# A change to a kernel

A Trainium2 kernel in raw Bass. Each change is traced through the code before it is run; then its result is given, and at the end why.

## The inputs

From the reference program:

~~~python
kernel_name = 'mk_gnn_resnorm_d1_gnn_r8_658456'
_drawn_inputs = setup_inputs
def setup_inputs(seed: int=0):
    np.random.seed(seed)
    _w = jnp.asarray
    def _rec_inputs():
        import jax
        import jax.numpy as jnp
        _gk = jax.random.key(seed)
        x = -0.0005121 + 1.001 * jax.random.normal(jax.random.fold_in(_gk, 1), (12500, 64), jnp.float32)
        src = jax.random.randint(jax.random.fold_in(_gk, 2), (400000,), 0, 12500, jnp.int32)
        dst = jnp.minimum((12500 * jax.random.uniform(jax.random.fold_in(_gk, 3), (400000,)) ** 2.0).astype(jnp.int32), 99999)
        _o = jnp.argsort(dst, stable=True)
        src = src[_o]
        dst = dst[_o]
        edge_attr_64 = -9.77346e-05 + 0.999888 * jax.random.normal(jax.random.fold_in(_gk, 12), (400000, 64), jnp.float32)
        return (x, src, dst, edge_attr_64)
    x, src, dst, edge_attr_64 = _rec_inputs()
    def _L0_gnn_setup():
        import jax, jax.numpy as jnp
        import numpy as np
        N_NODES = 6250
        N_EDGES = 100000
        NDIM_IN = 64
        EDIM = 64
        NDIM_OUT = 64
        key = jax.random.key(seed)
        ks = jax.random.split(key, 8)
        def xav(k, shape):
            fan_in, fan_out = (shape[0], shape[-1])
            std = np.sqrt(2.0) * np.sqrt(2.0 / (fan_in + fan_out))
            return jax.random.normal(k, shape, dtype=jnp.float32) * std
        return {'nfeats': jax.random.normal(ks[0], (N_NODES, NDIM_IN), dtype=jnp.float32), 'efeats': jax.random.normal(ks[1], (N_EDGES, EDIM), dtype=jnp.float32), 'W_ne': xav(ks[2], (NDIM_IN + EDIM, NDIM_OUT)), 'W_attn': xav(ks[3], (2 * NDIM_IN + EDIM, 1)), 'b_attn': jnp.zeros((1,), dtype=jnp.float32), 'W_out': xav(ks[4], (NDIM_IN + NDIM_OUT, NDIM_OUT)), 'src': jax.random.randint(ks[5], (N_EDGES,), 0, N_NODES, dtype=jnp.int64 if jax.config.jax_enable_x64 else jnp.int32), 'dst': jax.random.randint(ks[6], (N_EDGES,), 0, N_NODES, dtype=jnp.int64 if jax.config.jax_enable_x64 else jnp.int32)}
    _L0_gnn_all = _L0_gnn_setup()
    _L0_gnn_in = {k: v for k, v in _L0_gnn_all.items() if k in ('W_ne', 'W_attn', 'b_attn', 'W_out')}
    del _L0_gnn_all
    return {'x': x, 'src': src, 'dst': dst, 'edge_attr_64': edge_attr_64, 'L0_gnn_W_ne': _L0_gnn_in['W_ne'], 'L0_gnn_W_attn': _L0_gnn_in['W_attn'], 'L0_gnn_b_attn': _L0_gnn_in['b_attn'], 'L0_gnn_W_out': _L0_gnn_in['W_out']}
def setup_inputs(seed=0):
    import zlib
    import numpy as np
    out = dict(_drawn_inputs(seed))
    spreads = {}
    factors = {}
    for name, (base, spread) in spreads.items():
        noise = np.random.default_rng([zlib.crc32(name.encode()), seed]).standard_normal(out[name].shape)
        drawn = base * np.exp(spread * noise) if base else spread * noise
        out[name] = jnp.asarray(drawn.astype(out[name].dtype))
    for name, factor in factors.items():
        out[name] = (out[name] * factor).astype(out[name].dtype)
    return out
~~~

## The kernel

This version passes the check below. Parts that the changes do not touch are left out, as marked.

~~~python
from contextlib import ExitStack
import concourse.bass as bass
from concourse import mybir
F32 = mybir.dt.float32
I32 = mybir.dt.int32
U32 = mybir.dt.uint32
ALU = mybir.AluOpType
ACT = mybir.ActivationFunctionType
AX = mybir.AxisListType.X
AXY = mybir.AxisListType.XY
P = 128
J = 8
ST = P * J
RING = 10
LAG = 2
LEAD = 3
AHEAD = 3
F = 64
# ... lines 19 to 23 left out
AW = 2 * XW
SLOPE = 0.01
EPS = 1e-5
FAR = 2.0 ** 48
UNSEEN = 1e24
# ... lines 29 to 35 stand in the diff
    NB = -(-N // P)
    NL = N - (NB - 1) * P
    NT = -(-E // ST)
    JL = (E - (NT - 1) * ST) // P
    TURNS = (NT - 1) // RING
    PAIRS = NB // 2
    YT = YS = 7
    TC = -(-NT // P)
    EV = TURNS + (-NB // (RING // 2))
    EVENTS = (TURNS - EV) * RING // 2
    LAST = NB - BACK
# ... lines 47 to 53 stand in the diff
    with ctx:
        def sb(name, shape, dt=F32):
            return ctx.enter_context(nc.sbuf_tensor(name, shape, dt))
        def ps(name, shape, dt=F32):
            return ctx.enter_context(nc.psum_tensor(name, shape, dt))
        def sem(name):
            return ctx.enter_context(nc.semaphore(name))
# ... lines 61 to 63 left out
        ident = sb("ident", [P, P])
        pcol_i = sb("pcol_i", [P, 1], I32)
        pcol = sb("pcol", [P, 1])
        wcol_i = sb("wcol_i", [P, NB + 1], I32)
        wshift = sb("wshift", [P, NB + 1])
# ... lines 69 to 76 left out
        wz = sb("wz", [P, F])
        xt = sb("xt", [P, NB, F])
        y1 = sb("y1", [P, NB + 2, F])
        y0 = y1[:, 2:NB + 2, :]
        acc = sb("acc", [P, (NB + 1) * AW])
        accv = acc[:, :].rearrange("p (b f) -> p b f", f=AW)
# ... lines 83 to 91 left out
        trip = sb("trip", [1, (TURNS + 1) * WIDE], I32)
        turns = trip[:, :].rearrange("a (k w) -> a k w", w=WIDE)
        lowf = sb("lowf", [P, NT, 2])
        nidbias = sb("nidbias", [P, NT])
        half = sb("half", [P, NT, 2])
# ... lines 97 to 101 left out
        prod = sb("prod", [P, J * 2 * F])
        u = sb("u", [P, 2, J])
        um = sb("um", [P, ST])
        e1 = sb("e1", [P, ST])
        zb = sb("zb", [P, ST])
        zT = dbc[:, :, :].bitcast(F32)
        pT = sb("pT", [P, 2, 512])
        nbias = sb("nbias", [P, 1])
# ... lines 110 to 113 left out
        nn = sb("nn", [P, 1])
        ebias = sb("ebias", [P, 3])
        alpha = sb("alpha", [P, 2])
# ... lines 117 to 132 stand in the diff
        order = prod[0:1, NT + 2 * EVENTS:NT + 3 * EVENTS + GROUP + 1]
        final = order[:, 3:3 + EVENTS]
        epsv = sb("epsv", [P, 1])
        junk = sb("junk", [P, 1])
        ends_f = sb("ends_f", [1, 2])
        ends = sb("ends", [1, 2], I32)
        raw = acc[:, :].bitcast(I32)
        dst_t = raw[:, 0:TC * ST].rearrange("p (c e) -> p c e", c=TC)
        psE = ps("psE", [P, ST])
        psS = ps("psS", [P, ST])
        psT = ps("psT", [P, 2, 512])
        psG = ps("psG", [P, 512])
        psM = ps("psM", [P, 512])
        wa_v = psM[:, 0:2 * F].rearrange("p (k f) -> p k f", f=F)
        xT_y = psM[:, P:2 * P]
        y_out = psM[:, 2 * P:3 * P]
        z_out = psM[:, P:P + F]
        zT_ps = psM[:, 3 * P:4 * P]
# ... lines 151 to 163 left out
        out_done = sem("out_done")
# ... lines 165 to 178 left out
        y_ready = sem("y_ready")
        y_copied = sem("y_copied")
# ... lines 181 to 186 left out
        merged = sem("merged")
        node_set = sem("node_set")
        wn0 = sem("wn0")
        prod_done = sem("prod_done")
        cmax_done = sem("cmax_done")
        nbias_done = sem("nbias_done")
        bounds_done = sem("bounds_done")
        nn_done = sem("nn_done")
        ebias_done = sem("ebias_done")
        added = sem("added")
# ... lines 197 to 203 stand in the diff
        z_copied = sem("z_copied")
        z_done = sem("z_done")
        fin_l = sem("fin_l")
# ... lines 207 to 211 left out
        fin_s = sem("fin_s")
        fin_q = sem("fin_q")
        std_ready = sem("std_ready")
# ... lines 215 to 221 stand in the diff
        back_var = sem("back_var")
        back_std = sem("back_std")
        back_rows = sem("back_rows")
# ... lines 225 to 230 left out
        def _(sp):
# ... lines 232 to 234 left out
            def load_ef(t, s):
                sp.dma_start(Ve[:, s, :, :], (ef[bass.ds(t * ST, ST), :]).rearrange("(p j) f -> p j f", j=J)).then_inc(ef_in[s], 16)
            def load_dst(t, r):
                sp.dma_start(dbc[:, r, :], edge_rows(dst, t).rearrange("(a e) -> a e", a=1).broadcast_to((P, ST))).then_inc(d_in[r], 16)
# ... lines 239 to 241 left out
            def spread_scores(n, r):
                sp.wait_ge(u_out, 16 * n + 16)
                sp.dma_start(ubc[:, r, :], scores[r:r + 1, :].broadcast_to((P, ST))).then_inc(u_in[r], 16)
            for s in range(2):
                load_src(s, s)
            sp.dma_start(wa[:, :], w_att.rearrange("a b -> b a").broadcast_to((P, 3 * F))).then_inc(w_in, 16)
# ... lines 248 to 277 left out
            def step(k, s):
                t, n, r = RING * k + s, RING * k + (s - RING + LEAD), (s + LEAD) % 2
                store_scores(n, r)
                load_dst(n, r)
                spread_scores(n, r)
                if not isinstance(k, int) or s + AHEAD < RING:
                    ahead = (s + AHEAD) % RING
                    sp.wait_ge(h_in[ahead], 16 * J * (k + (1 if s + AHEAD >= RING else 0)))
                    load_src(t + AHEAD, ahead)
                sp.wait_ge(v_free[s], freed(s, k))
                load_ef(t, s)
# ... lines 289 to 291 left out
            blocks = [sp.alloc_register(f"block_sp{q}") for q in range(GROUP)]
            def finished(k):
                at = WIDE * (k - 2) + 2 * RING
                sp.load(blocks, trip[0:1, bass.ds(at, GROUP)] if not isinstance(k, int) else trip[0:1, at:at + GROUP])
            def store_rows(k, q):
                m = k - EV - 2
                at = sp.snap(blocks[q], min_val=0, max_val=NB - 3)
# ... lines 299 to 312 left out
            for s in range(RING):
                if s == RING - AHEAD:
                    sp.wait_ge(h_in[0], 16 * J * TURNS)
                    sp.dma_start(srcs[:, 0, 0:JL], src[full * ST:E].rearrange("(p j) -> p j", j=JL).bitcast(U32)).then_inc(idx_in[0], 16)
# ... lines 317 to 320 left out
            for s in range(RING - LEAD):
# ... lines 322 to 327 left out
                if s == 0:
                    sp.wait_ge(v_free[0], TURNS)
                    sp.dma_start(Ve[:, 0, 0:JL, :], ef[full * ST:E, :].rearrange("(p j) f -> p j f", j=JL)).then_inc(ef_in[0], 16)
            sp.wait_ge(u_done, full + 1)
            sp.dma_start(scores[full % 2, 0:JL * P].rearrange("(p j) -> p j", j=JL), u[:, full % 2, 0:JL]).then_inc(u_out, 16)
            sp.wait_ge(dnone_set, 1)
            sp.dma_start(dbc[:, full % 2, 0:JL * P], dst[full * ST:E].rearrange("(a e) -> a e", a=1).broadcast_to((P, JL * P))).then_inc(d_in[full % 2], 16)
# ... lines 335 to 348 stand in the diff
            nc.gpsimd.memset(ident[:, :], 0.0).then_inc(pool_step, 1)
            step += 1
            pool.wait_ge(pool_step, step)
            nc.gpsimd.affine_select(out=ident[:, :], in_=ident[:, :], compare_op=ALU.not_equal, fill=1.0, base=0,
# ... lines 353 to 356 left out
            def gather(s, n):
                for j in range(n):
                    nc.gpsimd.indirect_dma_start(Vx[:, s, j, 1:XW], None, x[:, :],
                                                 bass.IndirectOffsetOnAxis(ap=srcs[:, s, j:j + 1], axis=0)).then_inc(h_in[s], 16)
# ... lines 361 to 380 left out
        def _(act):
# ... lines 382 to 388 left out
            for c, (b, n) in enumerate(chunks):
                last = b + n == NB
# ... lines 391 to 400 left out
            nc.scalar.copy(wneT[:, :], psG[0:F, 0:P]).then_inc(wt_copied, 1)
            act.wait_ge(wz_ready, 1)
            nc.scalar.copy(wz[:, :], psG[:, P:P + F]).then_inc(wz_copied, 1)
# ... lines 404 to 407 left out
            def y_pair(n):
                act.wait_ge(y_ready, n + 2)
                nc.scalar.copy(xsT[:, :], xT_y)
                nc.scalar.copy(y1[:, bass.ds(2 * n, 2), :].rearrange("p b f -> p (b f)"), y_out).then_inc(y_copied, 1)
            def x_pair(n):
                nc.scalar.copy(xs[:, :], xt[:, bass.ds(2 * n, 2), :].rearrange("p b f -> p (b f)")).then_inc(xs_ready, 1)
            act.sem_inc(y_copied, 1)
            g = act.alloc_register("g_act")
            coming = [act.alloc_register(f"coming_count_act{i}") for i in range(RING)]
            act.reg_mov(g, 1)
            def weights_out(i):
                act.wait_ge(turned, g)
                nc.scalar.copy(pT[:, i, :], psT[:, i, :]).then_inc(pt[i], 1)
            def supertile(k, s, ahead):
                t = RING * k + s
                windows = act.snap(coming[s], min_val=1, max_val=NB)
                if ahead:
                    act.wait_ge(d_in[s % 2], 16 * (RING // 2 * k + s // 2) + 16)
                else:
# ... lines 427 to 451 stand in the diff
                    nc.scalar.activation(psE[:, :], um[:, :], ACT.Exp, bias=ebias[:, 1:2], scale=SLOPE)
# ... lines 453 to 466 stand in the diff
            act.wait_ge(trip_in, 32)
            act.wait_ge(node_set, 1)
            with act.Fori(0, YT) as k:
                counts(k)
                for s in range(RING):
                    if s < YS:
                        x_pair(YS * k + s)
                    supertile(k, s, True)
                    if s < YS:
                        y_pair(YS * k + s)
# ... lines 477 to 522 stand in the diff
            def step(ins):
                steps[0] += 1
                ins.then_inc(dve_step, 1)
                dve.wait_ge(dve_step, steps[0])
            nc.vector.memset(wo_xx[:, :], 0.0).then_inc(wo_cleared, 1)
            nc.vector.memset(xt[:, NB - 1, :], 0.0).then_inc(xpad, 1)
# ... lines 529 to 544 left out
            nc.vector.memset(acc[:, TC * ST:], 0.0).then_inc(acc_cleared, 1)
# ... lines 546 to 574 left out
            def edge_product(s):
                for k, rows in enumerate((Vx[:, s, :, 1:XW], Ve[:, s, :, :])):
                    last = nc.vector.tensor_tensor(prod[:, k * J * F:(k + 1) * J * F].rearrange("p (j f) -> p j f", f=F), rows,
# ... lines 578 to 588 left out
            nc.vector.memset(acc[:, 0:TC * ST], 0.0).then_inc(acc_cleared, 1)
            dve.wait_ge(consts, 2)
            step(nc.vector.tensor_copy(pcol[:, :], pcol_i[:, :]))
            step(nc.vector.tensor_copy(wshift[:, :], wcol_i[:, :]))
            step(nc.vector.tensor_scalar(wshift[:, :], wshift[:, :], -P * FAR, None, ALU.mult))
            dve.wait_ge(lowf_in, 16)
            step(nc.vector.tensor_scalar(half[:, :, 1], lowf[:, :, 1], pcol[:, 0:1], None, ALU.is_gt))
# ... lines 596 to 603 stand in the diff
            nc.vector.memset(psE[:, :], 0.0)
            step(nc.vector.memset(zb[:, :], 0.0))
            step(nc.vector.memset(psT[:, :, :], 0.0))
            dve.sem_inc(turned, 1)
            dve.sem_inc(e_done, 1)
            dve.sem_inc(alpha_done, 1)
            dve.sem_inc(prod_done, 2)
            dve.sem_inc(z_done, 1)
            dve.sem_inc(z_turned, 1)
            dve.sem_inc(fin_r, 1)
            dve.sem_inc(z_copied, 1)
            for q in range(GROUP):
                dve.sem_inc(rows_out[q], 32)
            dve.wait_ge(acc_cleared, 2)
            dve.sem_inc(node_set, 1)
# ... lines 619 to 624 left out
            coming_block = [dve.alloc_register(f"coming_block{i}") for i in range(RING)]
            coming_count = [dve.alloc_register(f"coming_count{i}") for i in range(RING)]
# ... lines 627 to 664 left out
            def prepare(f):
                b = bass.ds(f, 1)
                dve.wait_ge(z_turned, fp)
                dve.wait_ge(fin_r, fe)
                dve.wait_ge(rescaled, settled)
                nc.vector.tensor_scalar(fl[:, 0:1], accv[:, b, 0], TINY, None, ALU.max).then_inc(fin_l, 1)
                dve.wait_ge(fin_l, fp)
                nc.vector.reciprocal(fl[:, 0:1], fl[:, 0:1]).then_inc(fin_rl, 1)
                dve.wait_ge(fin_rl, fp)
                nc.vector.tensor_scalar(zs[:, :], accv[:, b, 1:1 + 2 * F].rearrange("p b f -> p (b f)"), fl[:, 0:1], None, ALU.mult).then_inc(zs_ready, 1)
                dve.reg_add(fp, fp, 1)
            def finish_block(f, q, product):
                b = bass.ds(f, 1)
                dve.wait_ge(z_done, product)
                nc.vector.tensor_tensor(zs[:, 0:F], z_out, y0[:, b, :].rearrange("p b f -> p (b f)"), ALU.add).then_inc(fin_y, 1)
                dve.wait_ge(fin_y, fe)
                nc.vector.scalar_tensor_tensor(fout[:, q, :], zs[:, 0:F], 0.0, xt[:, b, :].rearrange("p b f -> p (b f)"), ALU.max, ALU.add).then_inc(fin_r, 1)
                dve.reg_add(fe, fe, 1)
            def fold(q, n):
                squares = prod[:, 0:n * F].rearrange("p (b f) -> p b f", f=F)
                dve.wait_ge(fin_r, fe)
                nc.vector.tensor_reduce(fm[:, q:q + n], fout[:, q:q + n, :], AX, ALU.add).then_inc(fin_m, 1)
                dve.wait_ge(fin_m, ff)
                nc.vector.scalar_tensor_tensor(ro[:, q:q + n, :], fm[:, q:q + n].unsqueeze(2).broadcast_to((P, n, F)), -1.0 / F, fout[:, q:q + n, :], ALU.mult, ALU.add).then_inc(fin_c, 1)
                dve.wait_ge(fin_c, ff)
                nc.vector.tensor_tensor(squares, ro[:, q:q + n, :], ro[:, q:q + n, :], ALU.mult).then_inc(fin_s, 1)
                dve.wait_ge(fin_s, ff)
                nc.vector.tensor_reduce(fv[:, q:q + n], squares, AX, ALU.add).then_inc(fin_q, 1)
# ... lines 693 to 699 stand in the diff
                nc.vector.reciprocal(rs[:, q:q + n], fs[:, q:q + n]).then_inc(rs_ready, 1)
                dve.wait_ge(rs_ready, fd)
                nc.vector.tensor_tensor(ro[:, q:q + n, :], ro[:, q:q + n, :], rs[:, q:q + n].unsqueeze(2).broadcast_to((P, n, F)), ALU.mult).then_inc(scaled, 1)
                dve.reg_add(fd, fd, 1)
            def fold_group(k):
# ... lines 705 to 714 stand in the diff
                d = 1
                while d < NT:
                    step(nc.vector.tensor_tensor(firsts[:, 0:NT - d], firsts[:, 0:NT - d], firsts[:, d:NT], ALU.min))
                    d *= 2
                step(nc.vector.memset(ones[:, :], 1.0))
                step(nc.vector.memset(order[:, :], 0.0))
                step(nc.vector.tensor_scalar(reach[:, :], firsts[:, RING * EV:RING * EV + 2 * EVENTS:2], float(NB - 3), None, ALU.min))
# ... lines 722 to 730 stand in the diff
                t = RING * k + s
                s2, k2 = (s + 2) % RING, k + (s + 2) // RING
                r = s % 2
                dve.reg_mov(block_of[0], coming_block[s])
                dve.reg_mov(tile_of[0], t)
                dve.reg_mov(scored, 16 * (RING // 2 * k + s // 2) + 16)
# ... lines 737 to 745 stand in the diff
                                            half[:, ts, :].rearrange("p a k -> p (a k)").unsqueeze(2).broadcast_to((P, 2, 3)), ALU.mult).then_inc(wn0, 1)
                    dve.wait_ge(wn0, g)
                    nc.vector.tensor_tensor(wnode[:, :], picked[:, 0, :], picked[:, 1, :], ALU.add)
# ... lines 749 to 751 left out
                    nc.vector.tensor_tensor_reduce(out=um[:, :], in0=ubc[:, r, :], in1=psS[:, :], scale=1.0, scalar=-3e38,
                                                   op0=ALU.subtract, op1=ALU.max, accum_out=cmax[:, :]).then_inc(cmax_done, 1)
                    dve.wait_ge(cmax_done, g)
                    nc.vector.scalar_tensor_tensor(bounds[:, :], slopes[:, :], cmax[:, 0:1], wnode[:, :], ALU.mult, ALU.add).then_inc(bounds_done, 1)
                    dve.wait_ge(bounds_done, g)
                    nc.vector.tensor_reduce(nn[:, :], bounds[:, :], AX, ALU.min).then_inc(nn_done, 1)
                    dve.wait_ge(nn_done, g)
                    nc.vector.scalar_tensor_tensor(node[:, bass.ds(b, 2), 2], keep[:, ts, :].rearrange("p a k -> p (a k)"), nn[:, 0:1], node[:, bass.ds(b, 2), 2],
# ... lines 760 to 777 stand in the diff
                    dve.wait_ge(std_ready, k - EV + 1)
                    scale(0, GROUP)
                if finishing and s % 2 == 0:
# ... lines 781 to 787 stand in the diff
                    dve.wait_ge(ef_in[s2], 16 * k2 + 16)
                    if not isinstance(t, int):
                        dve.reg_mov(produced, t + 3)
                    dve.wait_ge(h_in[s2], 16 * J * k2 + 16 * (J if left != 2 else JL))
                    if y_steps is not None:
                        dve.wait_ge(y_ready, y_steps + 1)
                    edge_product(s2).then_inc(prod_done, 1)
                    dve.wait_ge(prod_done, done)
                    edge_score(r).then_inc(u_done, 1)
                    dve.wait_ge(u_done, done)
            def counts(k, more=()):
                n = 2 * RING + len(more)
                dve.load([r for pair in zip(coming_block, coming_count) for r in pair] + list(more),
                         trip[0:1, bass.ds(WIDE * k, n)] if not isinstance(k, int) else trip[0:1, WIDE * k:WIDE * k + n])
# ... lines 802 to 805 left out
            with dve.Fori(YT, EV) as k:
                counts(k)
                for s in range(RING):
                    supertile(k, s, RING, PAIRS + 1 if s == 0 else None)
            tabulate()
            with dve.Fori(EV, TURNS - 1) as k:
                counts(k, finish)
                for s in range(RING):
                    supertile(k, s, RING, None, True)
# ... lines 815 to 866 stand in the diff
            pe.wait_ge(w_in, 16 * 6)
            nc.tensor.transpose(psG[0:F, 0:P], wne[:, :], ident[:, :]).then_inc(wt_ready, 1)
            pe.wait_ge(wt_copied, 1)
            nc.tensor.matmul(psG[:, P:P + F], wneT[:, :], wo_z[:, :], start=True, stop=True).then_inc(wz_ready, 1)
            def y_turn():
                nc.tensor.transpose(xT_y, xs[:, :], ident[:, :])
            def y_multiply():
                return nc.tensor.matmul(y_out, xsT[:, :], wo_xx[:, :], start=True, stop=True)
            def y_pair(n):
                pe.wait_ge(xs_ready, n + 1)
                pe.wait_ge(y_copied, n + 1)
                y_turn()
                y_multiply().then_inc(y_ready, 1)
            g = pe.alloc_register("g_pe")
            coming = [pe.alloc_register(f"coming_pe{i}") for i in range(RING)]
            pe.reg_mov(g, 2)
            pe.sem_inc(y_ready, 1)
            def turn(i, n):
                for j in range(4 * i, min(n, 4 * i + 4)):
                    last = nc.tensor.transpose(psT[:, i, (j - 4 * i) * P:(j - 4 * i + 1) * P],
                                               e1[:, 0:n * P].rearrange("q (p j) -> q j p", j=n)[:, j, :], ident[:, :])
                return last
            def multiply(i, s, n):
                for j in range(4 * i, min(n, 4 * i + 4)):
                    last = nc.tensor.matmul(psG[:, 0:AW], pT[:, i, (j - 4 * i) * P:(j - 4 * i + 1) * P],
# ... lines 892 to 894 left out
            def counts(k):
                pe.load(coming, trip[0:1, bass.ds(WIDE * k, 2 * RING)].rearrange("a (t k) -> a t k", k=2)[:, :, 1])
            def window(s, n):
# ... lines 898 to 900 left out
                pe.wait_ge(merged, g)
# ... lines 902 to 904 left out
                multiply(1, s, n)
                pe.reg_add(g, g, 1)
            def z_multiply():
# ... lines 908 to 929 stand in the diff
                counts(k)
                for s in range(RING):
                    if s < YS:
                        pe.wait_ge(prod_done, RING * k + s + 3)
                        y_pair(YS * k + s)
                    supertile(RING * k + s, s, True)
            pe.wait_ge(y_copied, PAIRS + 1)
            pe.wait_ge(prod_done, RING * YT + 2)
            y_multiply().then_inc(y_ready, 1)
            with pe.Fori(YT, EV) as k:
# ... lines 940 to 965 stand in the diff
    import numpy as _np
    import concourse.bacc as _bacc
    from concourse import mybir as _mybir
# ... lines 969 to 981 left out
~~~

## The check

Each version is built for the chip and then run in the instruction-level simulator with its race detector on. The run must end, and the outputs must be finite and agree with the reference within bounds. A version can fail by a data race, a semaphore race, a deadlock, NaN or inf, wrong values, a read of memory that it has not written, or a refusal by the build. The simulator fills memory that was never written with NaN and refuses most reads of bytes that still belong to an earlier tile.

## Change 1, to the kernel above

~~~diff
--- before.py
+++ after.py
@@ -29,7 +29,7 @@
 KEEP = 1e30
 TINY = 1e-30
 CB = 14
-BACK = 6
+BACK = 4
 WIDE = 28
 def graph_attention(nc, x, src, dst, ef, w_ne, w_att, b_att, w_out, out):
     N, E = x.shape[0], src.shape[0]
@@ -47,7 +47,7 @@
     GROUP = RING // 2
     assert NT + 3 * EVENTS + GROUP + 1 <= J * 2 * F and 2 * RING + GROUP + 2 < WIDE
     assert TURNS * RING == NT - 1 and JL * P + (NT - 1) * ST == E and 4 < JL < J
-    assert E >= ST and 4 < BACK <= 8 and 0 < LAST and TURNS > EV + 2 and EV > YT + 1
+    assert E >= ST and 3 <= BACK <= 4 and 0 < LAST and TURNS > EV + 2 and EV > YT + 1
     assert YT * YS == PAIRS and 2 * PAIRS == NB and YS <= RING and YT < TURNS - 1
     chunks = [(b, min(CB, NB - b)) for b in range(0, NB, CB)]
     ctx = ExitStack()
@@ -117,16 +117,17 @@
         picked = sb("picked", [P, 2, 3])
         zs = sb("zs", [P, P])
         zTs = sb("zTs", [P, P])
-        fl = sb("fl", [P, BACK])
-        fm = sb("fm", [P, BACK])
-        fv = sb("fv", [P, BACK])
-        fs = sb("fs", [P, BACK])
-        rs = sb("rs", [P, BACK])
+        z4 = um[:, 0:BACK * 2 * F]
+        y4 = zb[:, 0:BACK * F]
+        r4 = zb[:, BACK * F:2 * BACK * F]
+        c4 = e1[:, 0:BACK * F]
+        fl = sb("fl", [P, GROUP])
+        fm = sb("fm", [P, GROUP])
+        fv = sb("fv", [P, GROUP])
+        fs = sb("fs", [P, GROUP])
+        rs = sb("rs", [P, GROUP])
         ro = sb("ro", [P, GROUP, F])
-        fy = prod[:, 0:BACK * F]
-        fr = prod[:, BACK * F:2 * BACK * F]
         fout = sb("fout", [P, GROUP, F])
-        nidlast = sb("nidlast", [P, 1])
         firsts = prod[0:1, 0:NT]
         ones = prod[0:1, NT:NT + EVENTS]
         reach = prod[0:1, NT + EVENTS:NT + 2 * EVENTS]
@@ -197,7 +198,6 @@
         rescaled = sem("rescaled")
         alpha_done = sem("alpha_done")
         u_done = sem("u_done")
-        all_merged = sem("all_merged")
         table = sem("table")
         zs_ready = sem("zs_ready")
         z_turned = sem("z_turned")
@@ -215,7 +215,15 @@
         rs_ready = sem("rs_ready")
         scaled = sem("scaled")
         rows_out = [sem(f"rows_out{q}") for q in range(GROUP)]
-        late_out = sem("late_out")
+        back_l = sem("back_l")
+        back_rl = sem("back_rl")
+        back_ready = sem("back_ready")
+        back_y = sem("back_y")
+        back_r = sem("back_r")
+        back_m = sem("back_m")
+        back_c = sem("back_c")
+        back_s = sem("back_s")
+        back_rs = sem("back_rs")
         back_turned = sem("back_turned")
         back_copied = sem("back_copied")
         back_done = sem("back_done")
@@ -335,14 +343,23 @@
             sp.dma_start(dbc[:, full % 2, JL * P:ST], dnone[:, :]).then_inc(d_in[full % 2], 16)
             spread_scores(full, full % 2)
             finished(TURNS + 1)
-            for q in range(GROUP - 1):
+            for q in range(GROUP):
                 store_rows(TURNS + 1, q)
             for q in range(GROUP):
-                sp.wait_ge(rows_out[q], 16 * (TURNS - EV) + (32 if q < GROUP - 1 else 16))
-            sp.wait_ge(back_rows, 1)
-            sp.dma_start(out[LAST * P:(NB - 1) * P, :].rearrange("(b p) f -> p b f", p=P), y0[:, LAST:NB - 1, :]).then_inc(out_done, 16)
-            sp.dma_start(out[(NB - 1) * P:N, :], y0[0:NL, NB - 1, :]).then_inc(out_done, 16)
-            sp.wait_ge(out_done, 32)
+                sp.wait_ge(rows_out[q], 16 * (TURNS - EV) + 32)
+            at_sp, rounds_sp, ready_sp, stored_sp = (sp.alloc_register(n) for n in ("at_sp", "rounds_sp", "ready_sp", "stored_sp"))
+            sp.load([at_sp, rounds_sp], ends[0:1, 0:2])
+            sp.reg_mov(ready_sp, 1)
+            sp.reg_mov(stored_sp, 32)
+            with sp.Fori(0, rounds_sp):
+                at = sp.snap(at_sp, min_val=0, max_val=LAST)
+                sp.wait_ge(back_rows, ready_sp)
+                sp.dma_start(out[bass.ds(at * P, (BACK - 1) * P), :].rearrange("(b p) f -> p b f", p=P), c4[:, 0:(BACK - 1) * F].rearrange("p (b f) -> p b f", f=F)).then_inc(out_done, 16)
+                sp.dma_start(out[(NB - 1) * P:N, :], c4[0:NL, (BACK - 1) * F:BACK * F]).then_inc(out_done, 16)
+                sp.wait_ge(out_done, stored_sp)
+                sp.reg_add(at_sp, at_sp, 1)
+                sp.reg_add(ready_sp, ready_sp, 1)
+                sp.reg_add(stored_sp, stored_sp, 32)
         @block.gpsimd
         def _(pool):
             step = 0
@@ -427,25 +444,11 @@
                     act.wait_ge(d_in[s % 2], 16 * (t // 2) + 32)
                 with act.Fori(0, windows) as w:
                     act.wait_ge(lowf_in, 16)
-                    if ahead:
-                        nc.scalar.activation(nbias[:, :], nidbias[:, bass.ds(t, 1)], ACT.Identity, bias=wshift[:, bass.ds(w, 1)]).then_inc(nbias_done, 1)
-                    else:
-                        here = act.snap(at_block, min_val=0, max_val=NB - 1)
-                        nc.scalar.activation(nbias[:, :], nidlast[:, :], ACT.Identity, bias=wshift[:, bass.ds(here, 1)]).then_inc(nbias_done, 1)
+                    nc.scalar.activation(nbias[:, :], nidbias[:, bass.ds(t, 1)], ACT.Identity, bias=wshift[:, bass.ds(w, 1)]).then_inc(nbias_done, 1)
                     act.wait_ge(nbias_done, g)
                     nc.scalar.activation(psS[:, :], dbc[:, s % 2, :], ACT.Square, bias=nbias[:, 0:1], scale=FAR).then_inc(sq_done, 1)
                     weights_out(0)
                     weights_out(1)
-                    if not ahead:
-                        act.wait_ge(z_turned, late)
-                        nc.scalar.copy(zTs[:, :], zT_ps).then_inc(z_copied, 1)
-                        for q in range(GROUP - 1):
-                            act.wait_ge(rows_out[q], 16 * (TURNS - EV) + 32)
-                        act.wait_ge(scaled, late_rows)
-                        rows = act.snap(of_block, min_val=0, max_val=NB - 3)
-                        act.dma_start(out[bass.ds(rows * P, P), :], ro[:, GROUP - 1, :]).then_inc(late_out, 16)
-                        act.reg_add(late_rows, late_rows, 1)
-                        act.reg_add(sent, sent, 16)
                     act.wait_ge(nn_done, g)
                     nc.scalar.activation(ebias[:, :], wnode[:, :], ACT.Identity, bias=nn[:, 0:1], scale=-1.0).then_inc(ebias_done, 1)
                     act.wait_ge(ebias_done, g)
@@ -453,14 +456,6 @@
                     nc.scalar.activation(zb[:, :], um[:, :], ACT.Exp, bias=ebias[:, 0:1]).then_inc(e_done, 1)
                     act.wait_ge(rescaled, g)
                     nc.scalar.activation(alpha[:, :], half[:, bass.ds(t, 1), :].rearrange("p a k -> p (a k)"), ACT.Exp, scale=ebias[:, 2:3]).then_inc(alpha_done, 1)
-                    if not ahead:
-                        act.reg_add(of_block, at_block, -BACK)
-                        act.reg_alu(of_block, of_block, 0, ALU.max)
-                        act.reg_add(at_block, at_block, 1)
-                        act.wait_ge(fin_q, late_var)
-                        nc.scalar.activation(fs[:, GROUP - 1:GROUP], fv[:, GROUP - 1:GROUP], ACT.Sqrt, bias=epsv[:, 0:1], scale=1.0 / F).then_inc(std_ready, 1)
-                        act.reg_add(late_var, late_var, 1)
-                        act.reg_add(late, late, 1)
                     act.reg_add(g, g, 1)
             def counts(k):
                 act.load(coming, trip[0:1, bass.ds(WIDE * k, 2 * RING)].rearrange("a (t k) -> a t k", k=2)[:, :, 1])
@@ -477,46 +472,50 @@
             def deviations(n, q, m):
                 act.wait_ge(fin_q, n)
                 nc.scalar.activation(fs[:, q:q + m], fv[:, q:q + m], ACT.Sqrt, bias=epsv[:, 0:1], scale=1.0 / F).then_inc(std_ready, 1)
-                nc.scalar.activation(junk[:, :], epsv[:, :], ACT.Exp)
             with act.Fori(YT, EV) as k:
                 counts(k)
                 for s in range(RING):
                     supertile(k, s, True)
-            with act.Fori(EV, TURNS) as k:
+            act.wait_ge(y_ready, PAIRS + 2)
+            nc.scalar.copy(y1[:, NB:NB + 2, :].rearrange("p b f -> p (b f)"), y_out).then_inc(y_copied, 1)
+            def z_copy(k, q):
+                act.wait_ge(z_turned, GROUP * (k - EV) + q + 2)
+                nc.scalar.copy(zTs[:, :], zT_ps).then_inc(z_copied, 1)
+            with act.Fori(EV, TURNS - 1) as k:
                 counts(k)
                 for s in range(RING):
                     supertile(k, s, True)
                     if s % 2:
-                        act.wait_ge(z_turned, GROUP * (k - EV) + s // 2 + 2)
-                        nc.scalar.copy(zTs[:, :], zT_ps).then_inc(z_copied, 1)
+                        z_copy(k, s // 2)
                     if s == 1:
                         deviations(k - EV + 1, 0, GROUP)
-            act.wait_ge(z_done, EVENTS + 1)
-            act.wait_ge(y_ready, PAIRS + 2)
-            nc.scalar.copy(y1[:, NB:NB + 2, :].rearrange("p b f -> p (b f)"), y_out).then_inc(y_copied, 1)
+                        nc.scalar.activation(junk[:, :], epsv[:, :], ACT.Exp)
+            counts(TURNS - 1)
+            for s in range(RING):
+                supertile(TURNS - 1, s, True)
+                if s % 2 and s // 2 < GROUP - 2:
+                    z_copy(TURNS - 1, s // 2)
+                if s == 1:
+                    deviations(TURNS - EV, 0, GROUP)
+                    nc.scalar.activation(junk[:, :], epsv[:, :], ACT.Exp)
+            act.load(coming[0:1], trip[0:1, WIDE * TURNS + 1:WIDE * TURNS + 2])
+            rounds, halves, round_act = (act.alloc_register(n) for n in ("rounds_act", "halves_act", "round_act"))
+            act.wait_ge(table, 1)
+            act.load([rounds], ends[0:1, 1:2])
+            act.reg_mov(halves, 1)
+            act.reg_mov(round_act, 1)
+            supertile(TURNS, 0, False)
             deviations(TURNS - EV + 1, 0, GROUP)
-            at_block, late, late_rows, late_var, of_block, sent = (act.alloc_register(n) for n in ("at_block", "late_act", "late_rows", "late_var", "of_block_act", "sent"))
-            act.reg_mov(sent, 16)
-            act.wait_ge(table, 1)
-            act.load([at_block, coming[0]], ends[0:1, 0:2])
-            act.load([of_block], trip[0:1, WIDE * (TURNS - 1) + 2 * RING + GROUP - 1:WIDE * (TURNS - 1) + 2 * RING + GROUP])
-            act.reg_mov(late, EVENTS + 2)
-            act.reg_mov(late_rows, TURNS - EV + 2)
-            act.reg_mov(late_var, TURNS - EV + 2)
-            act.wait_ge(rows_out[GROUP - 1], 16 * (TURNS - EV) + 16)
-            supertile(TURNS, 0, False)
             weights_out(0)
             weights_out(1)
-            act.wait_ge(scaled, late_rows)
-            rows = act.snap(of_block, min_val=0, max_val=NB - 3)
-            act.dma_start(out[bass.ds(rows * P, P), :], ro[:, GROUP - 1, :]).then_inc(late_out, 16)
-            act.reg_add(sent, sent, 16)
-            act.wait_ge(back_turned, 1)
-            nc.scalar.copy(pT[:, 0, :], psT[:, 0, :])
-            nc.scalar.copy(pT[:, 1, 0:(BACK - 4) * P], psT[:, 1, 0:(BACK - 4) * P]).then_inc(back_copied, 1)
-            act.wait_ge(late_out, sent)
-            act.wait_ge(back_var, 1)
-            nc.scalar.activation(fs[:, :], fv[:, :], ACT.Sqrt, bias=epsv[:, 0:1], scale=1.0 / F).then_inc(back_std, 1)
+            with act.Fori(0, rounds):
+                for i in range(2):
+                    act.wait_ge(back_turned, halves)
+                    nc.scalar.copy(pT[:, i, 0:2 * P], psT[:, i, 0:2 * P]).then_inc(back_copied, 1)
+                    act.reg_add(halves, halves, 1)
+                act.wait_ge(back_var, round_act)
+                nc.scalar.activation(fs[:, 0:BACK], fv[:, 0:BACK], ACT.Sqrt, bias=epsv[:, 0:1], scale=1.0 / F).then_inc(back_std, 1)
+                act.reg_add(round_act, round_act, 1)
         @block.vector
         def _(dve):
             steps = [0]
@@ -596,8 +595,6 @@
             step(nc.vector.tensor_scalar(half[:, :, 0], half[:, :, 1], -1.0, 1.0, ALU.mult, ALU.add))
             step(nc.vector.scalar_tensor_tensor(nidbias[:, :], half[:, :, 1], float(P), lowf[:, :, 0], ALU.mult, ALU.add))
             step(nc.vector.tensor_scalar(nidbias[:, :], nidbias[:, :], pcol[:, 0:1], -FAR, ALU.add, ALU.mult))
-            step(nc.vector.tensor_scalar(nidlast[:, :], half[:, NT - 1:NT, 1], float(P), pcol[:, 0:1], ALU.mult, ALU.add))
-            step(nc.vector.tensor_scalar(nidlast[:, :], nidlast[:, :], -FAR, None, ALU.mult))
             step(nc.vector.tensor_scalar(keep[:, :, :], half[:, :, :], -KEEP, KEEP, ALU.mult, ALU.add))
             dve.wait_ge(wz_copied, 1)
             nc.vector.memset(psG[:, :], 0.0)
@@ -693,7 +690,7 @@
                 dve.reg_add(ff, ff, 1)
             def finish_one(k, q):
                 dve.wait_ge(y_ready, PAIRS + 2)
-                dve.wait_ge(y_copied, PAIRS + 1)
+                dve.wait_ge(y_copied, PAIRS + 2)
                 dve.wait_ge(z_turned, fp)
                 finish_block(dve.snap(finish[q], min_val=0, max_val=NB - 3), q, fe)
             def scale(q, n):
@@ -705,10 +702,6 @@
                 for q in range(GROUP):
                     dve.wait_ge(rows_out[q], 16 * (k - EV + 1))
                 fold(0, GROUP)
-            def scale_late():
-                dve.wait_ge(std_ready, late_std)
-                scale(GROUP - 1, 1)
-                dve.reg_add(late_std, late_std, 1)
             def tabulate():
                 step(nc.vector.tensor_copy(firsts[:, 0:NT - 1].rearrange("a (k t) -> a k t", t=RING), turns[:, 0:TURNS, 0:2 * RING:2]))
                 step(nc.vector.tensor_copy(firsts[:, NT - 1:NT], turns[:, TURNS, 0:1]))
@@ -722,9 +715,8 @@
                 step(nc.vector.tensor_tensor_scan(final[:, :], ones[:, :], reach[:, :], 0.0, ALU.add, ALU.min))
                 for j in range(GROUP + 2):
                     step(nc.vector.tensor_copy(turns[:, EV:TURNS, 2 * RING + j], order[:, j:j + EVENTS:GROUP]))
-                step(nc.vector.tensor_copy(ends_f[:, 1:2], turns[:, TURNS, 0:1]))
-                step(nc.vector.tensor_scalar(ends_f[:, 0:1], final[:, EVENTS - 3:EVENTS - 2], float(BACK - 2), ends_f[:, 1:2], ALU.add, ALU.min))
-                step(nc.vector.tensor_scalar(ends_f[:, 1:2], ends_f[:, 0:1], -1.0, float(NB), ALU.mult, ALU.add))
+                step(nc.vector.tensor_scalar(ends_f[:, 0:1], final[:, EVENTS - 3:EVENTS - 2], float(LAST), None, ALU.min))
+                step(nc.vector.tensor_scalar(ends_f[:, 1:2], ends_f[:, 0:1], -1.0, float(LAST + 1), ALU.mult, ALU.add))
                 step(nc.vector.tensor_copy(ends[:, :], ends_f[:, :]))
                 dve.sem_inc(table, 1)
             def supertile(k, s, left, y_steps=None, finishing=False):
@@ -737,9 +729,6 @@
                 with dve.Fori(0, coming_count[s]):
                     b, tb, bb, bb1 = offsets()
                     ts = bass.ds(t, 1)
-                    if left == 0:
-                        prepare(dve.snap(of_block, min_val=0, max_val=LAST - 1))
-                        scale_late()
                     weigh()
                     dve.wait_ge(node_set, g)
                     nc.vector.tensor_tensor(picked[:, :, :], node[:, bass.ds(b, 2), :],
@@ -760,18 +749,9 @@
                                                    ALU.add, ALU.min).then_inc(node_set, 1)
                     merge_both(tb, bb)
                     rescale(bb1)
-                    if left == 0 or finishing and s % 2 == 1:
+                    if finishing and s % 2 == 1:
                         dve.reg_mov(settled, g)
                     pass_on()
-                    if left == 0:
-                        finish_block(dve.snap(of_block, min_val=0, max_val=LAST - 1), GROUP - 1, product)
-                        dve.wait_ge(late_out, late)
-                        fold(GROUP - 1, 1)
-                        dve.reg_add(late, late, 16)
-                        dve.reg_add(product, product, 1)
-                        dve.reg_add(at_block, at_block, 1)
-                        dve.reg_add(of_block, at_block, -BACK)
-                        dve.reg_alu(of_block, of_block, 0, ALU.max)
                 if finishing and s == 0:
                     fold_group(k)
                 if finishing and s == 3:
@@ -781,7 +761,7 @@
                     finish_one(k, s // 2)
                 if finishing and s == 0:
                     dve.wait_ge(fin_q, k - EV + 1)
-                if finishing and s % 2 == 1:
+                if finishing and s % 2 == 1 and (left == RING or s // 2 < GROUP - 2):
                     prepare(dve.snap(finish[s // 2 + 2], min_val=0, max_val=NB - 3))
                 if left >= 2:
                     done = t + 3 if isinstance(t, int) else produced
@@ -815,52 +795,60 @@
             counts(TURNS - 1, finish)
             for s in range(RING):
                 supertile(TURNS - 1, s, RING - s, None, True)
-            dve.sem_inc(prod_done, 1)
-            dve.wait_ge(y_copied, PAIRS + 2)
+            dve.load([coming_block[0], coming_count[0]], trip[0:1, WIDE * TURNS:WIDE * TURNS + 2])
+            supertile(TURNS, 0, 0)
+            at_dve, rounds_dve, round_dve, before_dve = (dve.alloc_register(n) for n in ("at_dve", "rounds_dve", "round_dve", "before_dve"))
+            dve.load([at_dve, rounds_dve], ends[0:1, 0:2])
+            dve.reg_mov(round_dve, 1)
             fold_group(TURNS)
-            dve.wait_ge(std_ready, TURNS - EV + 1)
-            scale(0, GROUP - 1)
-            at_block, of_block, late, late_std, product = (dve.alloc_register(n) for n in ("at_block_dve", "of_block_dve", "late_dve", "late_std", "product"))
-            dve.load([coming_block[0], coming_count[0]], ends[0:1, 0:2])
-            dve.sem_inc(late_out, 16)
-            dve.reg_mov(late, 32)
-            dve.reg_mov(late_std, TURNS - EV + 1)
-            dve.reg_mov(product, EVENTS + 2)
-            dve.reg_mov(at_block, coming_block[0])
-            dve.reg_add(of_block, at_block, -BACK)
-            dve.reg_alu(of_block, of_block, 0, ALU.max)
-            supertile(TURNS, 0, 0)
             b, tb, bb, bb1 = offsets()
             weigh()
             dve.wait_ge(alpha_done, g)
             merge_both(tb, bb)
             rescale(bb1)
+            dve.wait_ge(std_ready, TURNS - EV + 1)
+            scale(0, GROUP)
             dve.wait_ge(rescaled, g)
             pass_on()
             b, tb, bb, bb1 = offsets()
             merge_both(tb, bb)
-            dve.wait_ge(added, g)
-            dve.wait_ge(merged, g)
-            dve.sem_inc(all_merged, 1)
-            scale_late()
-            rows = y0[:, LAST:NB, :]
-            def wide(a):
-                return a[:, :].rearrange("p (b f) -> p b f", f=F)
-            def spread(a):
-                return a[:, :].unsqueeze(2).broadcast_to((P, BACK, F))
-            step(nc.vector.tensor_scalar(fl[:, :], accv[:, LAST:NB, 0], TINY, None, ALU.max))
-            step(nc.vector.reciprocal(fl[:, :], fl[:, :]))
-            dve.wait_ge(back_done, 1)
-            step(nc.vector.tensor_tensor(wide(fy), psE[:, 0:BACK * F].rearrange("p (b f) -> p b f", f=F), spread(fl), ALU.mult))
-            step(nc.vector.tensor_tensor(wide(fy), wide(fy), rows, ALU.add))
-            step(nc.vector.scalar_tensor_tensor(wide(fr), wide(fy), 0.0, xt[:, LAST:NB, :], ALU.max, ALU.add))
-            step(nc.vector.tensor_reduce(fm[:, :], wide(fr), AX, ALU.add))
-            step(nc.vector.scalar_tensor_tensor(rows, spread(fm), -1.0 / F, wide(fr), ALU.mult, ALU.add))
-            step(nc.vector.tensor_tensor(wide(fy), rows, rows, ALU.mult))
-            nc.vector.tensor_reduce(fv[:, :], wide(fy), AX, ALU.add).then_inc(back_var, 1)
-            dve.wait_ge(back_std, 1)
-            step(nc.vector.reciprocal(rs[:, :], fs[:, :]))
-            nc.vector.tensor_tensor(rows, rows, spread(rs), ALU.mult).then_inc(back_rows, 1)
+            def wide(a, n=F):
+                return a.rearrange("p (b f) -> p b f", f=n)
+            def spread(a, n=F):
+                return a.unsqueeze(2).broadcast_to((P, BACK, n))
+            with dve.Fori(0, rounds_dve):
+                dve.wait_ge(added, g)
+                dve.wait_ge(merged, g)
+                blocks = bass.ds(dve.snap(at_dve, min_val=0, max_val=LAST), BACK)
+                nc.vector.tensor_scalar(fl[:, 0:BACK], accv[:, blocks, 0], TINY, None, ALU.max).then_inc(back_l, 1)
+                dve.wait_ge(back_l, round_dve)
+                nc.vector.reciprocal(fl[:, 0:BACK], fl[:, 0:BACK]).then_inc(back_rl, 1)
+                dve.wait_ge(back_rl, round_dve)
+                nc.vector.tensor_tensor(wide(z4, 2 * F), accv[:, blocks, 1:1 + 2 * F], spread(fl[:, 0:BACK], 2 * F), ALU.mult).then_inc(back_ready, 1)
+                dve.wait_ge(back_done, round_dve)
+                nc.vector.tensor_tensor(wide(y4), wide(psE[:, 0:BACK * F]), y0[:, blocks, :], ALU.add).then_inc(back_y, 1)
+                dve.wait_ge(back_y, round_dve)
+                nc.vector.scalar_tensor_tensor(wide(r4), wide(y4), 0.0, xt[:, blocks, :], ALU.max, ALU.add).then_inc(back_r, 1)
+                dve.wait_ge(back_r, round_dve)
+                nc.vector.tensor_reduce(fm[:, 0:BACK], wide(r4), AX, ALU.add).then_inc(back_m, 1)
+                dve.wait_ge(back_m, round_dve)
+                nc.vector.scalar_tensor_tensor(wide(c4), spread(fm[:, 0:BACK]), -1.0 / F, wide(r4), ALU.mult, ALU.add).then_inc(back_c, 1)
+                dve.wait_ge(back_c, round_dve)
+                nc.vector.tensor_tensor(y4, c4, c4, ALU.mult).then_inc(back_s, 1)
+                dve.wait_ge(back_s, round_dve)
+                nc.vector.tensor_reduce(fv[:, 0:BACK], wide(y4), AX, ALU.add).then_inc(back_var, 1)
+                dve.wait_ge(back_std, round_dve)
+                nc.vector.reciprocal(rs[:, 0:BACK], fs[:, 0:BACK]).then_inc(back_rs, 1)
+                dve.wait_ge(back_rs, round_dve)
+                nc.vector.tensor_tensor(wide(c4), wide(c4), spread(rs[:, 0:BACK]), ALU.mult).then_inc(back_rows, 1)
+                dve.reg_add(before_dve, round_dve, round_dve)
+                dve.reg_add(before_dve, before_dve, before_dve)
+                dve.reg_add(before_dve, before_dve, before_dve)
+                dve.reg_add(before_dve, before_dve, before_dve)
+                dve.reg_add(before_dve, before_dve, before_dve)
+                dve.wait_ge(out_done, before_dve)
+                dve.reg_add(round_dve, round_dve, 1)
+                dve.reg_add(at_dve, at_dve, 1)
         @block.tensor
         def _(pe):
             pe.wait_ge(pool_step, 2)
@@ -908,22 +896,17 @@
                 return nc.tensor.matmul(z_out, zTs[:, :], wz[:, :], start=True, stop=True)
             def z_turn():
                 return nc.tensor.transpose(zT_ps, zs[:, :], ident[:, :])
-            def z_step(k, q):
+            def z_step(k, q, more=True):
                 pe.wait_ge(prod_done, RING * k + 2 * q + 4)
                 pe.wait_ge(z_copied, GROUP * (k - EV) + q + 1)
                 z_multiply().then_inc(z_done, 1)
-                pe.wait_ge(zs_ready, GROUP * (k - EV) + q + 1)
-                z_turn().then_inc(z_turned, 1)
+                if more:
+                    pe.wait_ge(zs_ready, GROUP * (k - EV) + q + 1)
+                    z_turn().then_inc(z_turned, 1)
             def supertile(t, s, ahead):
                 with pe.Fori(0, coming[s]):
-                    if not ahead:
-                        pe.wait_ge(zs_ready, late)
-                        z_turn().then_inc(z_turned, 1)
-                        pe.reg_add(late, late, 1)
-                        pe.wait_ge(z_copied, late)
-                        z_multiply().then_inc(z_done, 1)
                     window(s, J if ahead else JL)
-                if not isinstance(t, int):
+                if ahead:
                     pe.sem_inc(v_free[(s - 1) % RING], 1)
             pe.wait_ge(trip_in, 32)
             with pe.Fori(0, YT) as k:
@@ -940,26 +923,38 @@
                 counts(k)
                 for s in range(RING):
                     supertile(RING * k + s, s, True)
-            with pe.Fori(EV, TURNS) as k:
+            with pe.Fori(EV, TURNS - 1) as k:
                 counts(k)
                 for s in range(RING):
                     if s % 2:
                         z_step(k, s // 2)
                     supertile(RING * k + s, s, True)
-            late = pe.alloc_register("late_pe")
+            counts(TURNS - 1)
+            for s in range(RING):
+                if s % 2 and s // 2 < GROUP - 1:
+                    z_step(TURNS - 1, s // 2, s // 2 < GROUP - 2)
+                supertile(RING * (TURNS - 1) + s, s, True)
+            round_pe, rounds_pe, half_pe = (pe.alloc_register(n) for n in ("round_pe", "rounds_pe", "half_pe"))
+            pe.load(coming[0:1], trip[0:1, WIDE * TURNS + 1:WIDE * TURNS + 2])
             pe.wait_ge(table, 1)
-            pe.load(coming[0:1], ends[0:1, 1:2])
-            pe.reg_mov(late, EVENTS + 1)
+            pe.load([rounds_pe], ends[0:1, 1:2])
+            pe.reg_mov(round_pe, 1)
+            pe.reg_mov(half_pe, 1)
             supertile(NT - 1, 0, False)
             nc.tensor.transpose(psT[:, 0, 0:P], ident[:, :], ident[:, :]).then_inc(turned, 1)
-            pe.wait_ge(all_merged, 1)
-            for j in range(BACK):
-                last = nc.tensor.transpose(psT[:, j // 4, (j % 4) * P:(j % 4 + 1) * P], accv[:, LAST + j, 1:1 + 2 * F], ident[:, :])
-            last.then_inc(back_turned, 1)
-            pe.wait_ge(back_copied, 1)
-            for j in range(BACK):
-                last = nc.tensor.matmul(psE[:, j * F:(j + 1) * F], pT[:, j // 4, (j % 4) * P:(j % 4 + 1) * P], wz[:, :], start=True, stop=True)
-            last.then_inc(back_done, 1)
+            with pe.Fori(0, rounds_pe):
+                pe.wait_ge(back_ready, round_pe)
+                for j in range(BACK):
+                    last = nc.tensor.transpose(psT[:, j // 2, (j % 2) * P:(j % 2 + 1) * P], z4[:, j * P:(j + 1) * P], ident[:, :])
+                    if j % 2 or j == BACK - 1:
+                        last.then_inc(back_turned, 1)
+                for j in range(BACK):
+                    if j % 2 == 0:
+                        pe.wait_ge(back_copied, half_pe)
+                        pe.reg_add(half_pe, half_pe, 1)
+                    last = nc.tensor.matmul(psE[:, j * F:(j + 1) * F], pT[:, j // 2, (j % 2) * P:(j % 2 + 1) * P], wz[:, :], start=True, stop=True)
+                last.then_inc(back_done, 1)
+                pe.reg_add(round_pe, round_pe, 1)
 _INS = ['x', 'src', 'dst', 'edge_attr_64', 'L0_gnn_W_ne', 'L0_gnn_W_attn', 'L0_gnn_b_attn', 'L0_gnn_W_out']
 _OUTS = [((12500, 64), 'float32')]
 def kernel(**inputs):
~~~

### Trace

**Step 1, the hunks.**
- `BACK` 6→4; assert changed.
- `z4` aliases `um`; `y4`, `r4` alias `zb`; `c4` aliases `e1`. `fl..rs` get width GROUP. `fy`, `fr`, `nidlast`, `all_merged`, `late_out` go; nine `back_*` semaphores come.
- SP stores all five `ro` slots, then loops over rounds storing `c4`.
- ACT: the late-window code goes, the y copy moves before turn EV, the last turn is unrolled, and a rounds loop copies `psT` to `pT`.
- DVE: `finish_one` waits `y_copied` PAIRS+2; `ends` is recomputed; the last supertile is ordinary; a rounds loop follows.
- PE: `z_step` gains `more`, the last turn is unrolled, and a rounds loop works in `psT` and `psE`.

**Step 2, constants.** N=12500: NB=98, NL=84. NT=391, JL=5, TURNS=39, PAIRS=49, EV=19, EVENTS=100, LAST=94. Asserts: 391+300+6=697 ≤ 1024; 3<=4<=4; 39>21. All hold. `z4` is 512 wide in a 1024 buffer, `y4` and `r4` fill 0:512 of `zb`, `c4` is 256 of `e1`.

**Step 3, are all blocks stored?** `order` is three zeros and then `final`. Turns hold `order[5(k-EV)+j]`, so the last `finish_one` takes order[99]=final[96]. The scan adds 1 and takes the minimum with `reach`, so final[97] ≤ final[96]+1. `at = min(final[97], 94)` leaves no gap. Rounds = 95-at, at least 1. Each stores blocks at..at+2 and writes `c4` slot 3 to rows 12416..12499. For at<94 that slot is another block, but the last round (at=94) has slot 3 = block 97. Each round's stores are waited with `out_done, stored_sp`, so the overwrite is ordered. Upper row 94*128+384=12416, within bounds. A block may be finished twice: `prepare` and the rounds only read `accv`, so an earlier finish does not spoil the later one.

**Step 4, z pipeline in the last turn.** Events e=5(k-EV)+q. DVE prepares 95 in turns 19..37, then q=0,1,2 (`s // 2 < GROUP - 2`): 98. PE turns 95+3, so `z_turned`=99. ACT copies 95+3, so `z_copied`=99; PE at q=3 waits 5*19+4=99. PE multiplies 95+4, so `z_done`=100. The last `finish_one` is event 99 and uses multiply 98, the one at q=3. `prod_done` at q=3 needs 380+6+4=390, which DVE gives at t=387 (t+3). The removed `dve.sem_inc(prod_done, 1)` served q=4, now not issued. The starting values of `fp` and `fe` are left out; a start of 1 fits each count.

**Step 5, moved y copy.** `y_ready`: 1+49+1=51=PAIRS+2, reached by PE before turn YT's loop. `y_copied`: 1+49+1=51, so `finish_one` cannot block for ever. Could the ACT read of `psM` collide with PE's first `z_step`? That waits `prod_done` ≥ 194, incremented by DVE at the end of supertile 191, whose score step consumes `psS` from ACT's supertile 191, later in ACT's FIFO than the y copy. DVE's first read of `z_out` waits `y_copied` itself. No collision, and the removed wait on `z_done` protected only the old place.

**Step 6, last supertile.** ACT, DVE and PE load the count from trip row TURNS column 1, formerly not read in the shown code. The fill of `trip` is left out; `turns[:, TURNS, 0:1]` was already read and the tensor has that row. `nidbias[:, 390]` comes from a whole-tensor operation over `lowf` and `half`, so an unwritten column would already be a bad read. `wshift` with w=0.. gives the ordinary window shift. `v_free`: `if ahead` makes the unrolled last turn increment; `v_free[0]` gets one per turn at s=1, 39 in all, which is SP's wait `v_free[0], TURNS`.

**Step 7, tail deadlock?** ACT now waits `fin_q` ≥ 21 before the last `weights_out`. DVE's `fold_group(39)` comes right after its supertile loop, before the tail `weigh` and merges, and needs `rows_out` ≥ 336 = 32+19*16. SP's stores for turns 21..39 give 19, and turn 39's lie in partly hidden SP lines that the old `fold_group(39)` needed as well. `std_ready` reaches 20+1=21 before `scale(0, GROUP)`. Then `scaled` lets SP store turn 40: 32+320=352=16*20+32. No cycle.

**Step 8, first-round aliases.** `um` is last read by ACT's exponentials; the second increments `e_done`, and the DVE tail also waits `alpha_done`, later in that FIFO. `zb` is read by DVE's tail weigh, whose result passes through PE before the last merge. `e1` is read by PE turns preceding the products merged last. `added` and `merged` are waited before `accv` is read. PE's `psT` writes wait `back_ready`, after those merges; its last multiplies need ACT's tail copies, though the `pt` wait is in left-out lines. `psE` is written by PE after ACT's and DVE's uses, by the same chain.

**Step 9, rounds.** Round 1: `back_turned` 1,2; `halves` 1,2; `back_copied` 1,2; `half_pe` 1,2. Round 2: 3,4 on each. PE writes `psT` bank 0 for j=0,1 and bank 1 for j=2,3, so ACT's copy of half 0 is in another bank than PE's next writes. `pT` is rewritten only after `back_turned`, which follows earlier matmuls in PE order. Four matmuls with `start=True` share one `psE` bank, but each is a complete group in its own columns; the Trainium skill's PSUM page says `first_mm` clears bits, not data, so nothing is lost. `psE` is next written after the next `back_ready`. Each DVE dependency has its own wait: `back_l`, `back_rl`, `back_done`, `back_y`, `back_r`, `back_m`, `back_c`, `back_s`, `back_std`, `back_rs`.

**Step 10, is `c4` overwritten while stored?** `before_dve` is 2r then doubled four times: 32r. Two stores give 32 per round, so `out_done ≥ 32r` is the full count for both DMAs. The skill's DMA page says only the full count means landed; neither DMA of round r+1 is issued before SP's own wait, so no increments mix. SP loads `ends` behind its earlier `rows_out` wait, which follows from `scaled`, after `tabulate` on DVE.

**Step 11, operands.** `accv[:, blocks, 1:129]` is [128,4,128] against a broadcast of equal shape; 94+4=98 stays inside `y0`, `xt` and `accv`. Only one input of the `y4` add is in PSUM. Every buffer here starts at partition 0. PE writes only PSUM.

**Step 12, weighing.** No fault found. The riskiest new access is reuse of `e1`, `zb` and `um` in rounds, closed by `dve.wait_ge(out_done, before_dve)` between rounds and the `added`/`merged` waits before the first. What remains open is the hidden fill of trip's last count and the hidden window lines. The forecast is that the version passes.

Verdict before the run: it passes the check (chance of passing: 81 in 100).

### Result

The version failed with a data race.

~~~text
PsumBankConflict: PSUM bank conflict (core 0): Activation READ(psM) and the earlier DVE READ(psM) both use PSUM bank 7, partitions 0-31, and nothing orders them: the earlier instruction is DVE instruction #2731 and engine Activation is only synchronized with DVE instructions through #2729.
Prior Instruction I-6164 : DVE TensorTensor out=[dt.float32@prod_set+512:[[1024, 128], [1, 512]]] in=[dt.float32@V_set+1600:[[11018, 128], [1, 512]], dt.float32@psM_set+64:[[512, 128], [0, 8], [1, 64]]] op=AluOpType.mult  update:S[prod_done]++1
Current Instruction I-2800 : ACT TensorCopy wait:S[y_ready]>=51 out=[dt.float32@y1_set+6272:[[6400, 128], [1, 128]]] in=[dt.float32@psM_set+256:[[512, 128], [1, 128]]]  update:S[y_copied]++1
~~~

## Trying a fix

The ACT copy of `y_out` (`psM_set+256`, `y_ready` >= 51) and DVE #2731, the `Ve` half of `edge_product` reading `wa_v` at `psM_set+64`, share bank 7. The change moved the copy from after a wait on `z_done` to directly after turns YT..EV-1. PE raises `y_ready` to 51 after only `prod_done` >= 10*7+2 = 72, so that wait orders none of the later products. ACT follows supertile 189 only up to its windows; that supertile's product comes after them and is what raises `prod_done` to 189+3 = 192. The copy therefore needs `prod_done` >= RING * EV + 2. Product 193 already waits for ACT's supertile 190, behind the copy. In `y_pair` and `z_copy` PE's own `prod_done` wait, one per step, supplies this order. Waiting on ACT keeps the move.

~~~diff
--- before.py
+++ after.py
@@ -478,4 +478,5 @@
                     supertile(k, s, True)
             act.wait_ge(y_ready, PAIRS + 2)
+            act.wait_ge(prod_done, RING * EV + 2)
             nc.scalar.copy(y1[:, NB:NB + 2, :].rearrange("p b f -> p (b f)"), y_out).then_inc(y_copied, 1)
             def z_copy(k, q):
~~~

With `prod_done` >= 192 every product up to supertile 189 is finished before the copy, and the next one depends on ACT work behind it. DVE reaches count 192 without ACT's supertile 190, so no cycle should arise. PE's first write for z waits for 194, also behind the copy. The risk is a second fault in the new rounds or in the unrolled last turn, which this stop at turn EV left unexercised; their counts and banks agree on recount, as far as printed. Chance of passing: 82 in 100.

The patched version passed the check.

The pass confirms that the copy at its new place needed the product's completion, and that the rounds and the unrolled last turn pass this check; the patched version was not run on a chip. The patch cures the fault: the wait asks for exactly the last product before the copy. It gives up only the overlap of that copy, and of the ACT work queued behind it, with supertile 189's product. The whole change stays, and the printed code shows no other place to mend.

## Why change 1 failed

The deciding rule is in the message and in the Trainium skill's PSUM page: two engines reading one bank and quadrant at once collide, even at disjoint columns. Before the change, `act.wait_ge(z_done, EVENTS + 1)` kept these lines safe, because PE reaches that count only behind its last `z_step` wait on `prod_done`. On a chip. By that page it raises `PSUM_COLLISION` and mostly returns wrong read data when the reads overlap; whether they do here was not run.

The trace in hindsight. Step 5 went wrong. It asked only about "the ACT read of `psM`" against PE's first `z_step`, added that "DVE's first read of `z_out` waits `y_copied` itself", and ended "No collision". It never listed all readers of the bank, leaving out `wa_v`, printed as a view of `psM`.

Its claim that the removed `z_done` wait "protected only the old place" hid a second role. Reaching `EVENTS + 1` meant that PE had passed every `z_step` wait on `prod_done`, the last of them met through `dve.sem_inc(prod_done, 1)` after all products.

The printed neighbours show the pattern: `pe.wait_ge(prod_done, RING * k + s + 3)` stands before each `y_pair` of PE, and `z_step` waits for `prod_done` again. Step 12's "No fault found" inherited the error.

To carry over. When a PSUM access is moved, list every access by another engine to that bank and quadrant, through whichever view and reads included, and find for each the wait or chain of waits that orders it at the new place. Ask also what a removed wait implied through the engine that raised it.
